# A change to a kernel

A Trainium2 kernel in Tile for eight cores. Each change is traced through the code before it is run; then its result is given, and at the end why.

## The inputs

From the reference program:

~~~python
kernel_name = 'mk_conv_seq_d1_conv_nchw512_be1c3b'
_drawn_inputs = setup_float32
def setup_float32(seed: int = 0):
    np.random.seed(seed)
    _w = jnp.asarray
    def _rec_inputs():
        import jax
        import jax.numpy as jnp
        _gk = jax.random.key(0)
        x = 7.22e-05 + 1 * jax.random.normal(jax.random.fold_in(_gk, 1), (16, 512, 32, 32), jnp.float32)
        return x
    x = _rec_inputs()
    def _L0_conv_setup():
        import jax, jax.numpy as jnp
        import numpy as np
        EPS_W = 0.0001
        EPS_PIX = 1e-08
        B_CONTRIB = 0.3
        def normalize_weight(w, eps=EPS_W):
            O = w.shape[0]
            fan_in = w.size // O
            wf = w.reshape(O, fan_in)
            n = jnp.linalg.norm(wf, axis=1, keepdims=True)
            alpha = np.float32(np.sqrt(1.0 / fan_in, dtype=np.float32))
            return (wf / (eps + alpha * n)).reshape(w.shape)
        def pixnorm(x, eps=EPS_PIX):
            return x / jnp.sqrt(jnp.mean(x * x, axis=-1, keepdims=True) + eps)
        key = jax.random.key(0)
        k1, k2, k3 = jax.random.split(key, 3)
        B, C, H, W = (16, 512, 32, 32)
        x = jax.random.normal(k1, (B, C, H, W), dtype=jnp.float32)
        w_proj = jax.random.normal(k2, (3 * C, C, 1, 1), dtype=jnp.float32)
        w_out = jax.random.normal(k3, (C, C, 1, 1), dtype=jnp.float32)
        return {'x': x, 'w_proj': w_proj, 'w_out': w_out}
    _L0_conv_all = _L0_conv_setup()
    _L0_conv_in = {k: v for k, v in _L0_conv_all.items() if k in ('w_proj', 'w_out', )}
    del _L0_conv_all
    return {
        "x": x,
        "L0_conv_w_proj": _L0_conv_in["w_proj"],
        "L0_conv_w_out": _L0_conv_in["w_out"],
    }
def setup_float32(seed=0):
    import zlib
    import numpy as np
    out = dict(_drawn_inputs(seed))
    spreads = {}
    factors = {}
    for name, (base, spread) in spreads.items():
        noise = np.random.default_rng([zlib.crc32(name.encode()), seed]).standard_normal(out[name].shape)
        drawn = base * np.exp(spread * noise) if base else spread * noise
        out[name] = jnp.asarray(drawn.astype(out[name].dtype))
    for name, factor in factors.items():
        out[name] = (out[name] * factor).astype(out[name].dtype)
    return out
def setup_inputs():
    return {k: jnp.asarray(v).astype(jnp.bfloat16) for k, v in setup_float32(0).items()}
~~~

## The kernel

This version passes the check below.

~~~python
import heapq
import math
from collections import deque
from concourse import mybir, bass
from concourse.libnrt import PhysicalAddress, get_dma_mask_from_physical, logical_to_physical_core_id
from concourse.masks import make_identity
BF = mybir.dt.bfloat16
F32 = mybir.dt.float32
ACT = mybir.ActivationFunctionType
ALU = mybir.AluOpType
ET = mybir.EngineType
AX = mybir.AxisListType
NB, CT, NP, NQ, N = 2, 4, 4, 4, 1024
WIN, NST, NMM = 2, 2, 4
HOR, SLACK, BAL, YU, AU, AS, TU, VU, OU = 9.0, 1600.0, 5000.0, 2.2, 6.0, 0.4, 2.5, 1.6, 2.6
ORDER = [(0, p, q) for p in range(2) for q in range(NQ)]
ORDER += [(0, p, q) for p in range(2, NP) for q in range(2)]
ORDER += [(0, 2, 2), (0, 2, 3), (1, 0, 0), (0, 3, 2), (1, 1, 0), (0, 3, 3), (1, 0, 1), (1, 2, 0), (1, 3, 0)]
ORDER += [(1, p, 1) for p in range(1, NP)] + [(1, p, q) for q in range(2, NQ) for p in range(NP)]
EPS_W, EPS_PIX, B_C = 1e-4, 1e-8, 0.3
SAFE = 160.0
A_C = 1.0 - B_C
DIV = math.sqrt(A_C * A_C + B_C * B_C)
def input_shard_spec():
    return {"x": (("core_a", "core_b", "hbm"), None, None, None)}
def kernel(tc, ins, outs):
    nc = tc.nc
    x, wp, wo, out = ins["x"], ins["L0_conv_w_proj"], ins["L0_conv_w_out"], outs[0]
    PE, V, S, G = nc.tensor, nc.vector, nc.scalar, nc.gpsimd
    xv = x[:, :, :, :].rearrange("b (t p) h w -> b p t (h w)", p=128)
    ov = out[:, :, :, :].rearrange("b (t p) h w -> b t p (h w)", p=128)
    ovr = out[:, :, :, :].rearrange("(r b) c h w -> b r c (h w)", b=NB)
    wpv = wp[:, :, :, :].rearrange("(p e t d) c u v -> e d p t (c u v)", p=NP, e=2, t=3, d=64)
    wov = wo[:, :, :, :].rearrange("(t p) c u v -> p t (c u v)", p=128)
    events = [(0, 0, 4, 0, 512), (0, 0, 4, 512, 512), (1, 0, 4, 0, 256), (1, 0, 4, 256, 256), (1, 0, 4, 512, 256),
              (1, 0, 2, 768, 256), (1, 2, 2, 768, 256)]
    from contextlib import ExitStack
    with ExitStack() as es:
        pool = lambda name, bufs, **k: es.enter_context(tc.tile_pool(name=name, bufs=bufs, **k))
        cp = pool("const", 1)
        dp = pool("dram", 1, space=bass.MemoryType.DRAM)
        wk = pool("work", 3)
        qkp = pool("qk", 8)
        ppool = pool("probs", 4)
        ps_s = pool("ps_s", NST, space=bass.MemoryType.PSUM)
        ps_m = pool("ps_m", NMM, space=bass.MemoryType.PSUM)
        land = [dp.tile([7, nt, 128, nf], BF, name=f"land{i}") for i, (b, t0, nt, f0, nf) in enumerate(events)]
        ys = [cp.tile([128, nt, nf], BF, name=f"y{i}") for i, (b, t0, nt, f0, nf) in enumerate(events)]
        cc = es.enter_context(tc.collective(
            replica_groups=[list(range(8))], shared_outs=[l[:] for l in land], sems=len(events)))
        es.enter_context(tc.manual_schedule(engines={ET.PE, ET.Pool, ET.DVE, ET.Activation}))
        wr = cp.tile([128, NP, 3, 512], BF, name="wr")
        wor = cp.tile([128, CT, 512], BF, name="wor")
        xs = [cp.tile([128, CT, N], BF, name=f"x{b}") for b in range(NB)]
        for e, q in ((0, nc.sync), (1, nc.scalar)):
            q.dma_start(out=wr[e * 64:e * 64 + 64, 0], in_=wpv[e][:, 0])
        for f, q in ((0, nc.sync), (512, nc.scalar)):
            q.dma_start(out=xs[0][:, :, f:f + 512], in_=xv[0][:, :, f:f + 512])
        for p in range(1, NP):
            for e in range(2):
                nc.sync.dma_start(out=wr[e * 64:e * 64 + 64, p], in_=wpv[e][:, p])
        nc.sync.dma_start(out=wor[:], in_=wov)
        nc.sync.dma_start(out=xs[1][:], in_=xv[1])
        ident = cp.tile([128, 128], BF, name="ident")
        make_identity(nc, ident[:])
        epsc = cp.tile([128, 1], F32, name="epsc")
        G.memset(epsc[:], EPS_PIX)
        S.preload_act_table_set("natural_log_exp_and_others")
        warm = cp.tile([128, 512], BF, name="warm")
        V.memset(warm[:], 0.0)
        pw = ps_s.tile([128, 2, 2, 256], F32, name="st")
        for i in range(18):
            PE.matmul(pw[:, i % 2].rearrange("p a b -> p (a b)"), warm[:, 0:128], warm[:], start=True, stop=True)
        ev, seq = [], [0]
        free, ready = dict(ACT=0.0, DVE=0.0, POOL=0.0), dict(ACT=[], DVE=[], POOL=[])
        done, mm, nm = {}, [0.0] * NMM, [0]
        def push(t, chain):
            if chain:
                seq[0] += 1
                heapq.heappush(ev, (t, seq[0], chain))
        def drain_events(t):
            while True:
                best = (ev[0][0], "") if ev else (1e30, "")
                for eng, q in ready.items():
                    while q and q[0][3][0] is None:
                        heapq.heappop(q)
                    if q:
                        best = min(best, (max(free[eng], q[0][4]), eng)) if len(q) == 1 else \
                            min(best, (max(free[eng], min(z[4] for z in q)), eng))
                if best[0] > t:
                    return
                if best[1] == "":
                    t0, _, chain = heapq.heappop(ev)
                    opts, mark = chain[0][:2]
                    if isinstance(opts, (int, float)):
                        push(t0 + opts, chain[1:])
                        continue
                    prio = chain[0][2] if len(chain[0]) > 2 else 1
                    box = [chain]
                    for o in opts:
                        seq[0] += 1
                        heapq.heappush(ready[o[0]], (prio, seq[0], o, box, t0))
                    continue
                now, eng = best
                prio, _, (_, dur, emit), box, t0 = heapq.heappop(ready[eng])
                chain, box[0] = box[0], None
                e = free[eng] = max(now, t0) + dur
                emit()
                if chain[0][1] is not None:
                    chain[0][1](e)
                push(e + 60, chain[1:])
        def dn(*name):
            return lambda e: done.__setitem__(name, e + 100)
        def fr(*name):
            k = nm[0] % NMM
            nm[0] += 1
            mm[k] = 1e17
            def mark(e):
                mm[k] = e + 60
                if name:
                    done[name] = e + 100
            return mark
        wnorm = cp.tile([128, 16], F32, name="wnorm")
        wscale = cp.tile([128, 16], F32, name="wscale")
        wT = [cp.tile([128, CT, 384], BF, name=f"wT{p}") for p in range(NP)]
        woT = [cp.tile([128, CT, 128], BF, name=f"woT{c}") for c in range(CT)]
        def w_prep(srcs, col, mul, names, t0):
            n, left, ws_ = len(srcs), [len(srcs)], wscale[:, col:col + len(srcs)]
            def square(i, act):
                sq = wk.tile([128, 512], BF, name="wsa" if act else "wsv", bufs=1)
                acc = wnorm[:, col + i:col + i + 1]
                if act:
                    S.activation(sq[:], srcs[i], ACT.Square, accum_out=acc)
                else:
                    V.scalar_tensor_tensor(out=sq[:], in0=srcs[i], scalar=1.0, in1=srcs[i], op0=ALU.mult, op1=ALU.mult,
                                           accum_out=acc)
            def root():
                S.activation(ws_, wnorm[:, col:col + n], ACT.Ln)
                S.activation(ws_, ws_, ACT.Exp, scale=0.5)
            def inv():
                V.tensor_scalar(ws_, ws_, EPS_W * math.sqrt(512.0), 1.0 / mul, op0=ALU.add, op1=ALU.mult)
                V.reciprocal(ws_, ws_)
            def scale(i):
                scaled[names[i]] = wk.tile([128, 512], BF, name="ws", bufs=4)
                V.tensor_scalar(scaled[names[i]][:], srcs[i], wscale[:, col + i:col + i + 1], None, op0=ALU.mult)
            def last(e):
                left[0] -= 1
                if not left[0]:
                    push(e + 60, [([("ACT", 200, root)], None), ([("DVE", 200, inv)], None)] +
                         [([("DVE", 260, lambda i=i: scale(i))], dn("s", *names[i])) for i in range(n)])
            for i in range(n):
                push(t0, [([("ACT", 620, lambda i=i: square(i, True)), ("DVE", 600, lambda i=i: square(i, False))], last)])
        scaled = {}
        def w_transpose(name, dst):
            pt = ps_m.tile([128, CT, 128], BF, name="pt", tag="mm")
            for c in range(CT):
                PE.transpose(pt[:, c, :], scaled[name][:, c * 128:c * 128 + 128], ident[:])
            return [([("DVE", 331, lambda: V.tensor_copy(dst, pt[:])), ("ACT", 500, lambda: S.copy(dst, pt[:]))], fr(*name), 0)]
        safe = [cp.tile([128, 32], BF, name=f"safe{b}") for b in range(NB)]
        for b in range(NB):
            G.memset(safe[b][:], 1.0)
        ones = cp.tile([128, 128], BF, name="ones")
        G.memset(ones[:], 1.0)
        bad = [cp.tile([1, 1], mybir.dt.int32, name=f"bad{b}") for b in range(NB)]
        keep = [cp.tile([128, 1], mybir.dt.uint8, name=f"keep{b}") for b in range(NB)]
        bad_reg = {}
        def flag(b):
            pf = ps_m.tile([128, 32], F32, name="pf", tag="mm")
            PE.matmul(pf[:], ones[:], safe[b][:], start=True, stop=True)
            def low():
                lo = wk.tile([128, 1], F32, name="lo")
                V.tensor_reduce(lo[:], pf[:], axis=AX.X, op=ALU.min)
                V.tensor_scalar(bad[b][:], lo[0:1, :], 127.5, None, op0=ALU.is_lt)
                V.tensor_scalar(keep[b][:], lo[:], 127.5, None, op0=ALU.is_ge)
            return [([("DVE", 200, low)], fr("F", b), 0)]
        def load_flag(b):
            bad_reg[b] = nc.values_load(bad[b][0:1, 0:1], engines=[ET.PE, ET.Activation, ET.DVE, ET.Pool, ET.SP])
            done["FL", b] = 0.0
            return []
        def guard(b):
            with tc.If(bad_reg[b] > 0):
                st = ps_m.tile([128, 512], F32, name="st", tag="mm")
                with tc.For_i(0, 8) as it:
                    for p in range(NP):
                        attention_with_max(b, p, it * 128, st)
            done["G", b] = 0.0
            return [([("DVE", 300, lambda: None)], fr(), 0)]
        def attention_with_max(b, p, i0, st):
            qkT, ve = qkv[b, p]["qkT"], qkv[b, p]["ve"]
            of = wk.tile([128, 128], BF, name="of", bufs=1)
            qf = wk.tile([128, 128], BF, name="qf", bufs=1)
            V.tensor_copy(qf[:], qkT[:, 0, bass.ds(i0, 128)])
            for e in range(2):
                sl = slice(e * 64, e * 64 + 64)
                def rows(k):
                    PE.matmul(st[:], qf[sl, :], qkT[sl, 1, k * 512:k * 512 + 512], start=True, stop=True)
                mx = wk.tile([128, 8], F32, name="mx", bufs=1)
                for k in range(2):
                    rows(k)
                    V.tensor_reduce(mx[:, k:k + 1], st[:], axis=AX.X, op=ALU.max)
                V.tensor_tensor(mx[:, 2:3], mx[:, 0:1], mx[:, 1:2], op=ALU.max)
                V.tensor_scalar(mx[:, 3:4], mx[:, 2:3], -0.125, None, op0=ALU.mult)
                pr = wk.tile([128, 1024], BF, name="pr", bufs=1)
                prT = wk.tile([128, 2, 512], BF, name="prT", bufs=1)
                for k in range(2):
                    rows(k)
                    S.activation(pr[:, k * 512:k * 512 + 512], st[:], ACT.Exp, bias=mx[:, 3:4], scale=0.125,
                                 accum_out=mx[:, 4 + k:5 + k])
                for k in range(2):
                    for j in range(4):
                        PE.matmul(st[:, j * 128:j * 128 + 128], pr[:, k * 512 + j * 128:k * 512 + j * 128 + 128], ident[:],
                                  start=True, stop=True)
                    V.tensor_copy(prT[:, k, :], st[:])
                for j in range(8):
                    PE.matmul(st[:, 0:64], prT[:, j // 4, j % 4 * 128:j % 4 * 128 + 128], ve[:, j, e, 0:64],
                              start=j == 0, stop=j == 7)
                V.tensor_tensor(mx[:, 6:7], mx[:, 4:5], mx[:, 5:6], op=ALU.add)
                V.reciprocal(mx[:, 7:8], mx[:, 6:7])
                V.tensor_scalar(of[:, e * 64:e * 64 + 64], st[:, 0:64], mx[:, 7:8], None, op0=ALU.mult)
            PE.matmul(st[:, 0:128], of[:], ident[:], start=True, stop=True)
            V.tensor_copy(oT[b][:, p, bass.ds(i0, 128)], st[:, 0:128])
        qkv = {}
        def qkv_proj(b, p, t):
            if t == 0:
                d = dict(
                    raw=wk.tile([128, 8, 384], BF, name="raw"), ve=qkp.tile([128, 8, 2, 65], BF, name="ve"),
                    qkT=qkp.tile([128, 2, N], BF, name="qkT"), ms=wk.tile([128, 8, 6], F32, name="ms"),
                    r=wk.tile([128, 8, 6], BF, name="r"), qkn=wk.tile([128, 8, 256], BF, name="qkn", bufs=2))
                qkv[b, p] = d
                G.memset(d["ve"][:, :, :, 64:65], 1.0)
            d = qkv[b, p]
            raw, ms, r = d["raw"], d["ms"], d["r"]
            pm = ps_m.tile([128, 384], F32, name="pm", tag="mm")
            for c in range(CT):
                PE.matmul(pm[:], xs[b][:, c, t * 128:t * 128 + 128], wT[p][:, c, :], start=c == 0, stop=c == CT - 1)
            chain = [([("DVE", 465, lambda: V.tensor_copy(raw[:, t, :], pm[:])),
                       ("ACT", 500, lambda: S.copy(raw[:, t, :], pm[:]))], fr(), 0)]
            if t % 2:
                two = raw[:, t - 1:t + 1, :]
                sq = [None]
                def square(act):
                    sq[0] = wk.tile([128, 2, 384], BF, name="sq")
                    if act:
                        S.activation(sq[0][:], two, ACT.Square)
                    else:
                        G.tensor_tensor(sq[0][:], two, two, op=ALU.mult)
                chain.append(([("ACT", 750, lambda: square(True)), ("POOL", 1600, lambda: square(False))], None))
                chain.append(([("DVE", 865, lambda: V.tensor_reduce(
                    ms[:, t - 1:t + 1, :], sq[0][:].rearrange("p t (s d) -> p t s d", d=64), axis=AX.X, op=ALU.add))],
                    dn("R", b, p, t)))
            if t % 4 == 3:
                hs = slice(t - 3, t + 1)
                rw = raw[:, hs, :].rearrange("p t (s d) -> p t s d", d=64)
                def root():
                    ln = wk.tile([128, 4, 6], F32, name="ln")
                    S.activation(ln[:], ms[:, hs, :], ACT.Ln, bias=epsc[:, 0:1], scale=1.0 / 64)
                    S.activation(r[:, hs, :], ln[:], ACT.Exp, scale=-0.5)
                def check():
                    c1 = wk.tile([128, 8, 4], F32, name="c1")
                    c2 = wk.tile([128, 8, 4], BF, name="c2")
                    G.tensor_tensor(c1[:], ms[:, :, 0:4], r[:, :, 0:4], op=ALU.mult)
                    G.tensor_tensor(c1[:], c1[:], r[:, :, 0:4], op=ALU.mult)
                    G.tensor_scalar(c2[:], c1[:], SAFE, None, op0=ALU.is_le)
                    G.tensor_tensor(safe[b][:], safe[b][:], c2[:].rearrange("p t s -> p (t s)"), op=ALU.mult)
                def qk_(eng):
                    eng.tensor_tensor(d["qkn"][:, hs, :].rearrange("p t (s d) -> p t s d", d=64), rw[:, :, 0:4, :],
                                      r[:, hs, 0:4].unsqueeze(3).to_broadcast([128, 4, 4, 64]), op=ALU.mult)
                def v_():
                    G.tensor_tensor(d["ve"][:, hs, :, 0:64], rw[:, :, 4:6, :],
                                    r[:, hs, 4:6].unsqueeze(3).to_broadcast([128, 4, 2, 64]), op=ALU.mult)
                chain.append(([("ACT", 400, root)], None if t < 7 else lambda e: push(e + 60, [([("POOL", 500, check)], dn("C", b, p))])))
                chain.append(([("POOL", 1900, lambda: qk_(G)), ("DVE", 1140, lambda: qk_(V))], dn("A", b, p, t)))
                chain.append(([("POOL", 1000, v_)], dn("V", b, p, t // 4)))
            return chain
        def qkv_transpose(b, p, h):
            d = qkv[b, p]
            pt = ps_m.tile([128, 2, 512], BF, name="pt", tag="mm")
            for s_ in range(2):
                for i in range(4):
                    PE.transpose(pt[:, s_, i * 128:i * 128 + 128], d["qkn"][:, h * 4 + i, s_ * 128:s_ * 128 + 128], ident[:])
            return [([("DVE", 600, lambda: V.tensor_copy(d["qkT"][:, :, h * 512:h * 512 + 512], pt[:])),
                  ("ACT", 960, lambda: S.copy(d["qkT"][:, :, h * 512:h * 512 + 512], pt[:]))], fr("T", b, p, h), 0)]
        probs = {}
        def scores(u, jj):
            b, p, q = u
            if jj == 0:
                probs[u] = ppool.tile([128, 4, 2, 2, 256], BF, name="P")
            qkT = qkv[b, p]["qkT"]
            st = ps_s.tile([128, 2, 2, 256], F32, name="st")
            for k in range(2):
                j = 2 * jj + k
                for e in range(2):
                    sl = slice(e * 64, e * 64 + 64)
                    PE.matmul(st[:, e, k, :], qkT[sl, 1, j * 128:j * 128 + 128], qkT[sl, 0, q * 256:q * 256 + 256],
                              start=True, stop=True)
            return st
        def exps(u, jj, st):
            S.activation(probs[u][:, jj], st[:], ACT.Exp, scale=0.125)
        oall = {}
        oT = [cp.tile([128, NP, N], BF, name=f"oT{b}") for b in range(NB)]
        po_ = {}
        def av(u, j0=0, j1=8):
            b, p, q = u
            P, ve = probs[u], qkv[b, p]["ve"]
            if j0 == 0:
                po_[u] = ps_m.tile([128, 2, 2, 65], F32, name="po", tag="mm"), fr("AV", u)
            po, mark = po_[u]
            for e in range(2):
                for i in range(2):
                    for j in range(j0, j1):
                        PE.matmul(po[:, i, e, :], P[:, j // 2, e, j % 2, i * 128:i * 128 + 128], ve[:, j, e, :],
                                  start=(j == 0 if j1 - j0 == 8 else j == e == i == 0),
                                  stop=(j == 7 if j1 - j0 == 8 else j == 7 and e == i == 1))
            if j1 < 8:
                return []
            def norm():
                oall[u] = wk.tile([128, 2, 2, 64], BF, name="oall", bufs=5)
                rl = wk.tile([128, 2, 2], F32, name="rl")
                V.reciprocal(rl[:], po[:, :, :, 64])
                V.tensor_tensor(oall[u][:], po[:, :, :, 0:64], rl[:].unsqueeze(3).to_broadcast([128, 2, 2, 64]), op=ALU.mult)
            return [([("DVE", 450, norm)], mark, 0)]
        def o_transpose(us):
            pt = ps_m.tile([128, len(us), 256], BF, name="pt", tag="mm")
            for k, u in enumerate(us):
                for i in range(2):
                    PE.transpose(pt[:, k, i * 128:i * 128 + 128], oall[u][:, i].rearrange("p e d -> p (e d)"), ident[:])
            b, p, q = us[0]
            if len(us) == 1:
                dst, src = oT[b][:, p, q * 256:q * 256 + 256], pt[:, 0, :]
            elif us[1][2] == q:
                dst, src = oT[b][:, p:p + 2, q * 256:q * 256 + 256], pt[:]
            else:
                dst, src = oT[b][:, p, q * 256:q * 256 + 512].rearrange("p (a f) -> p a f", a=2), pt[:]
            m = fr()
            def mark(e):
                m(e)
                for u in us:
                    done["OT", u] = e + 100
            if ("G", b) in done:
                return [([("DVE", 70 + 270 * len(us), lambda: V.copy_predicated(
                    dst, keep[b][:].unsqueeze(2).to_broadcast([128, len(us), 256]) if len(us) > 1 else
                    keep[b][:].to_broadcast([128, 256]), src))], mark, 0)]
            return [([("DVE", 70 + 131 * len(us), lambda: V.tensor_copy(dst, src)),
                      ("ACT", 130 + 215 * len(us), lambda: S.copy(dst, src))], mark, 0)]
        pm_ = {}
        def out_proj(b, q, ch, p0=0, p1=NP):
            if p0 == 0:
                pm_[b, q, ch] = ps_m.tile([128, 2, 256], F32, name="pm", tag="mm"), fr("Y", b, q, ch)
            pm, mark = pm_[b, q, ch]
            for c in range(2):
                for p in range(p0, p1):
                    PE.matmul(pm[:, c, :], woT[2 * ch + c][:, p, :], oT[b][:, p, q * 256:q * 256 + 256], start=p == 0 and (p1 - p0 == NP or c == 0),
                              stop=p == NP - 1 and (p1 - p0 == NP or c == 1))
            if p1 < NP:
                return []
            for n, (eb, t0, nt, f0, nf) in enumerate(events):
                if eb == b and t0 <= 2 * ch < t0 + nt and f0 <= q * 256 < f0 + nf:
                    break
            dst = ys[n][:, 2 * ch - t0:2 * ch - t0 + 2, q * 256 - f0:q * 256 - f0 + 256]
            def res():
                V.scalar_tensor_tensor(out=dst, in0=xs[b][:, 2 * ch:2 * ch + 2, q * 256:q * 256 + 256], scalar=A_C / DIV,
                                       in1=pm[:], op0=ALU.mult, op1=ALU.add)
            chain = [([("DVE", 598, res)], mark, 0)]
            if 2 * ch + 2 == t0 + nt and q * 256 + 256 == f0 + nf:
                m0 = mark
                chain[0] = (chain[0][0], lambda e: (m0(e), print("EVENT", n, e, flush=True)), 0)
                if n < len(events) - 2:
                    chain.append(([("POOL", 500, lambda: send(n))], None))
                    chain.append((8500 if n < 2 else 5500, None))
                    chain.append(([("POOL", 500, lambda: receive(n))], None))
                elif n == len(events) - 1:
                    chain.append(([("POOL", 500, last_pieces)], None))
            return chain
        first = [True]
        def store_own(n, q):
            b, t0, nt, f0, nf = events[n]
            q.dma_start(out=ov[b, t0:t0 + nt, :, f0:f0 + nf].rearrange("t p f -> p t f"), in_=ys[n][:])
        def store_others(n, q, arm):
            b, t0, nt, f0, nf = events[n]
            ld, sem = land[n], cc.sems[n]
            tot = 0
            for rr in range(1, 8):
                ph = logical_to_physical_core_id(arm.logical + rr, 0)
                tot += get_dma_mask_from_physical(ph, arm.pa.phys).bit_count()
            cc.wait_inc(sem, tot, acquire=[ld[:]])
            q.dma_start(out=ovr[b, 1:8, t0 * 128:(t0 + nt) * 128, f0:f0 + nf], in_=ld.rearrange("r t p f -> r (t p) f"))
        def remote(n, arm):
            r = arm.logical % 8
            pa = PhysicalAddress.from_phys(logical_to_physical_core_id(arm.logical - r, 0))
            mask = get_dma_mask_from_physical(arm.pa.phys, pa.phys)
            cc.remote_dma(land[n][r - 1].rearrange("t p f -> p t f"), ys[n][:], remote_sem=cc.sems[n],
                          pid=pa.pnc, routing_id=pa.rid, dma_engine_mask=mask)
        def send(n):
            for arm in tc.SwitchCoreId([ET.Pool, ET.SP], n=128):
                if arm.logical % 8 == 0:
                    if first[0]:
                        cc.wait_entry_barrier(synchronizes=[land[n][:]])
                    store_own(n, nc.sync)
                else:
                    remote(n, arm)
            first[0] = False
        def receive(n):
            for arm in tc.SwitchCoreId([ET.Pool, ET.SP], n=128):
                if arm.logical % 8 == 0:
                    store_others(n, nc.sync, arm)
        def last_pieces():
            n = len(events) - 2
            for arm in tc.SwitchCoreId([ET.Pool, ET.SP, ET.Activation], n=128):
                if arm.logical % 8 == 0:
                    store_own(n, nc.sync)
                    store_own(n + 1, nc.scalar)
                    store_others(n, nc.sync, arm)
                    store_others(n + 1, nc.scalar, arm)
                else:
                    remote(n, arm)
                    remote(n + 1, arm)
        units = ORDER
        pos = {u: n for n, u in enumerate(units)}
        first_use = {}
        for n, (b, p, q) in enumerate(units):
            first_use.setdefault((b, p), n)
        work = []
        def add(urg, cost, needs, name, emit):
            work.append((urg, len(work), cost, needs, name, emit))
        for (b, p), n in first_use.items():
            if b == 0:
                for t in range(3):
                    add(n - 8.0, 264, [("s", "w", p, t)], ("w", p, t),
                        lambda p=p, t=t: w_transpose(("w", p, t), wT[p][:, :, t * 128:t * 128 + 128]))
            for t in range(8):
                add(n - AU + AS * t - 9 * (n == 0), 790, [("w", p, t) for t in range(3)], ("A", b, p, t),
                    lambda b=b, p=p, t=t: qkv_proj(b, p, t))
            for h in range(2):
                add(n - TU - 9 * (n == 0), 528, [("A", b, p, 4 * h + 3)], ("T", b, p, h), lambda b=b, p=p, h=h: qkv_transpose(b, p, h))
        for c in range(CT):
            add(13, 264, [("s", "wo", c)], ("wo", c), lambda c=c: w_transpose(("wo", c), woT[c][:]))
        end = units[-1]
        for n, u in enumerate(units):
            b, p, q = u
            need = [("V", b, p, 0), ("V", b, p, 1)]
            if u == end:
                add(n + 1.5, 792, [("P3", u)] + need, ("AVA", u), lambda u=u: av(u, 0, 6))
                add(n + 1.6, 264, [("P", u)], ("AVB", u), lambda u=u: av(u, 6, 8))
            else:
                add(n + VU, 1056, [("P", u)] + need, ("AV", u), lambda u=u: av(u))
        pairs = [[(0, p, q), (0, p, q + 1)] for p in range(NP) for q in (0, 2)]
        pairs += [[(1, p, q), (1, p + 1, q)] for q in range(NQ) for p in (0, 2)]
        pairs[-1:] = [[u] for u in pairs[-1]]
        for us in pairs:
            add(max(pos[u] for u in us) + OU, 132 * len(us), [("AV", u) for u in us], ("OT", us), lambda us=us: o_transpose(us))
        for b in range(NB):
            first_y = min(max(pos[b, p, q] for p in range(NP)) for q in range(NQ))
            add(first_y - 1, 60, [("C", b, p) for p in range(NP)], ("F", b), lambda b=b: flag(b))
            add(first_y - 0.5, 100, [("F", b)], ("FL", b), lambda b=b: load_flag(b))
            add(first_y + YU - 0.3, 1800, [("FL", b)], ("G", b), lambda b=b: guard(b))
        for b in range(NB):
            for q in range(NQ):
                last = max(pos[b, p, q] for p in range(NP))
                for ch in range(2):
                    w = [("wo", c) for c in range(2 * ch, 2 * ch + 2)]
                    f = lambda *a, b=b, q=q, ch=ch: out_proj(b, q, ch, *a)
                    if (b, q) == (1, NQ - 1):
                        add(last + 1.55, 788, [("G", b)] + [("OT", (b, p, q)) for p in range(NP - 1)] + w, ("YA", b, q, ch), lambda f=f: f(0, NP - 1))
                        add(last + 3.2, 263, [("OT", (b, NP - 1, q))], ("YB", b, q, ch), lambda f=f: f(NP - 1, NP))
                    else:
                        add(last + YU, 1050, [("G", b)] + [("OT", (b, p, q)) for p in range(NP)] + w, ("Y", b, q, ch), f)
        work.sort(key=lambda w: w[:2])
        st_free, ns, backlog, act_end = [0.0] * NST, 0, [0], [0.0]
        tiles = deque((u, jj) for u in units for jj in range(4))
        for p, t0 in enumerate((4100.0, 8000.0, 22000.0, 40000.0)):
            w_prep([wr[:, p, t_, :] for t_ in range(3)], 3 * p, 1.0, [("w", p, t_) for t_ in range(3)], t0)
        w_prep([wor[:, c, :] for c in range(CT)], 12, B_C / DIV, [("wo", c) for c in range(CT)], 55000.0)
        t = 5000.0
        while work or tiles:
            drain_events(t)
            cur = pos[tiles[0][0]] if tiles else 99
            def start(need):
                return max([done.get(z, 1e18) for z in need], default=0.0)
            def pick(t, cur):
                for i, w in enumerate(work):
                    if w[0] > cur + HOR:
                        break
                    if start(w[3]) <= t and (w[4][0] in ("AVB", "YB", "FL") or mm[nm[0] % NMM] <= t):
                        return i
                return None
            if tiles:
                n, tl = 0, list(tiles)[:WIN]
                for i, (u, jj) in enumerate(tl):
                    b, p, q = u
                    need = [("T", b, p, 0), ("T", b, p, 1)]
                    if jj == 0 and pos[u] >= 4:
                        need.append(("AV", units[pos[u] - 4]))
                    if start(need) <= t and st_free[(ns + i) % NST] <= t + 108:
                        n += 1
                    else:
                        break
                hungry = max(act_end[0] - t, 0) + 904 * backlog[0] < SLACK
                rem = sum(w[2] for w in work) + (263 + 108) * len(tiles)
                want = min(len(tl), WIN if rem > 904 * len(tiles) + BAL else 1)
                if n >= want and (hungry or pick(t, cur) is None):
                    t += 108
                    for i in range(n):
                        u, jj = tiles.popleft()
                        print("MODEL", 4, t, "S", u, jj, flush=True)
                        st = scores(u, jj)
                        t += 263
                        backlog[0] += 1
                        def mark(e, u=u, jj=jj, k=ns % NST):
                            st_free[k] = e + 100
                            backlog[0] -= 1
                            act_end[0] = e
                            if jj >= 2:
                                done["P3" if jj == 2 else "P", u] = e + 150
                        st_free[ns % NST] = 1e17
                        ns += 1
                        push(t + 150, [([("ACT", 904, lambda u=u, jj=jj, st=st: exps(u, jj, st))], mark, 0)])
                    t += 108
                    continue
            best = pick(t, cur)
            if best is None:
                t += 25
                if t > 1e6:
                    raise RuntimeError(f"no work can start: {[w[4] for w in work[:8]]} {tiles}")
                continue
            urg, _, cost, needs, name, emit = work.pop(best)
            print("MODEL", dict(w=4, wo=4, A=4, T=8, AV=32, AVA=24, AVB=8, F=1, FL=0, G=0, OT=2 * (len(name[1]) if name[0] == "OT" else 0), Y=8, YA=6, YB=2)[name[0]], t, name, flush=True)
            t += cost
            push(t + 60, emit())
        drain_events(1e9)
~~~

## The check

Each version is built for the chip and then run in the instruction-level simulator with its race detector on. The run must end, and the outputs must be finite and agree with the reference within bounds. A version can fail by a data race, a semaphore race, a deadlock, NaN or inf, wrong values, a read of memory that it has not written, or a refusal by the build. The simulator fills memory that was never written with NaN and refuses most reads of bytes that still belong to an earlier tile. Tile gives a tile its slot at its first write; tiles of one tag take their slots in the order in which the code first writes them, while other ready work may be reordered; a deadlock over slots is found when the kernel is built.

## Change 1, to the kernel above

~~~diff
--- before.py
+++ after.py
@@ -12,11 +12,13 @@
 AX = mybir.AxisListType
 NB, CT, NP, NQ, N = 2, 4, 4, 4, 1024
 WIN, NST, NMM = 2, 2, 4
-HOR, SLACK, BAL, YU, AU, AS, TU, VU, OU = 9.0, 1600.0, 5000.0, 2.2, 6.0, 0.4, 2.5, 1.6, 2.6
-ORDER = [(0, p, q) for p in range(2) for q in range(NQ)]
-ORDER += [(0, p, q) for p in range(2, NP) for q in range(2)]
-ORDER += [(0, 2, 2), (0, 2, 3), (1, 0, 0), (0, 3, 2), (1, 1, 0), (0, 3, 3), (1, 0, 1), (1, 2, 0), (1, 3, 0)]
-ORDER += [(1, p, 1) for p in range(1, NP)] + [(1, p, q) for q in range(2, NQ) for p in range(NP)]
+HOR, SLACK, BAL, YU, AU, AS, TU, VU, OU = 27.642, 5324.478, 6888.829, -2.886, 7.161, 0.208, 8.467, 0.782, -6.806
+ORDER = [
+    (0, 0, 0), (0, 0, 1), (1, 0, 0), (0, 0, 2), (0, 1, 0), (0, 2, 1), (0, 1, 2), (0, 2, 3),
+    (0, 0, 3), (1, 1, 1), (0, 1, 1), (0, 2, 0), (0, 3, 1), (0, 3, 0), (0, 1, 3), (0, 3, 3),
+    (1, 1, 0), (0, 3, 2), (0, 2, 2), (1, 2, 0), (1, 2, 1), (1, 0, 1), (1, 3, 1), (1, 3, 0),
+    (1, 2, 2), (1, 3, 2), (1, 0, 2), (1, 1, 2), (1, 0, 3), (1, 1, 3), (1, 2, 3), (1, 3, 3),
+]
 EPS_W, EPS_PIX, B_C = 1e-4, 1e-8, 0.3
 SAFE = 160.0
 A_C = 1.0 - B_C
~~~

### Trace

1. The hunks.
   - Hunk 1 alters the pacing numbers: HOR 27.642, SLACK 5324, BAL 6889, YU -2.886, AU 7.161, AS 0.208, TU 8.467, VU 0.782, OU -6.806. They set urgencies in `work` and hence emission order. No tile, tag or shape changes.
   - Hunk 2 replaces ORDER with an interleaved list. It feeds `units`, `pos`, `first_use`, the `probs` rotation, the lifetime of `oall`, and the order of out_proj and sends.

2. Is ORDER complete? Image 0 has p0 at 0,1,3,8; p1 at 4,10,6,14; p2 at 11,5,18,7; p3 at 13,12,17,15 (q0 to q3). Image 1 has p0 at 2,21,26,28; p1 at 16,9,27,29; p2 at 19,20,24,30; p3 at 23,22,25,31. That is 32 distinct units. `units[-1]` is (1,3,3), which `pairs[-1:]` and the YA/YB split still expect. Closed.

3. `ppool` has 4 bufs. `need.append(("AV", units[pos[u] - 4]))` holds unit n's scores until the AV of n-4 is done, so P is safe by position. `qkp` has 8 bufs for 8 (b,p) pairs. Closed.

4. `qkn` has 2 bufs. T's urgency n-8.467 lies below A's n-7.161, and T needs `("A", b, p, 4*h+3)`, so a T becomes the preferred job once ready. No overrun shows from these lines alone.

5. `oall` is the next rotation: `wk.tile([128, 2, 2, 64], BF, name="oall", bufs=5)`, created in `norm` for each AV. Its only reader is `o_transpose(us)`, which needs `[("AV", u) for u in us]`, both members. Are more than five ever live? For image 0 the pairs are (0,p,0)+(0,p,1) and (0,p,2)+(0,p,3); for image 1 they are (1,0,q)+(1,1,q) and (1,2,q)+(1,3,q).

6. Running the AVs in position order:
   - 0 and 1: (0,0,0), (0,0,1) pair up and can be transposed; both slots come free.
   - 2: (1,0,0) live, partner (1,1,0) at 16. Count 1.
   - 3: (0,0,2), partner at 8. Count 2.
   - 4: (0,1,0), partner at 10. Count 3.
   - 5: (0,2,1), partner at 11. Count 4.
   - 6: (0,1,2), partner at 14. Count 5.
   - 7: (0,2,3), partner at 18. Count 6.

   The norm at 7 finds all five slots held by tiles whose readers do not yet exist. The earliest release is the transpose of (0,0,2)+(0,0,3), which needs the norm of position 8.

7. Can that norm go round? DVE is in `tc.manual_schedule(engines={ET.PE, ET.Pool, ET.DVE, ET.Activation})`, so the emitted order stands, and the Trainium skill says VectorE is strict FIFO. The norm of 8 sits behind the blocked norm of 7. The Python model does not see this: its DVE chain `("DVE", 450, norm)` has no slot test, so it marks AV done and emits onward. The real order is a cycle.

8. Could AV 8 be emitted before AV 7? AV urgency is n+0.782 and `pick` takes the lowest startable one, so only a late V of (0,2) could swap them. Then 2,3,4,6,8 come first and (0,0,2)+(0,0,3) frees, but 5, 7 and 9 follow: (1,0,0), (0,1,0), (0,1,2), (0,2,1), (0,2,3), (1,1,1) again make six. Only a further inversion, 10 before 9, would escape. The old order kept partners adjacent or few apart, so five sufficed.

9. Output order. `first_y` for image 0: q maxima are 13, 12, 18, 15. Y urgencies are therefore 9.114 for q1 and 10.114 for q0. Both become ready on the same (0,3,0)+(0,3,1) transpose, so q1 goes first. `q * 256 + 256 == f0 + nf` with ch 1 then attaches `send(0)` to q1's chain, while q0's half of `ys[0]` has later PE jobs of 1050 each. `send` reads `ys[n][:]`, half unwritten. Likewise q3 (15) is urged before q2 (18), though they share their pairs. This is a second fault, of the unwritten-read kind.

10. Guard: `guard(b)` reads all qkT, while needs name only FL, from C. T has urgency 3.533 for (0,3) against G's 8.814, so T is preferred once its A is done; an open margin, not needed for the verdict.

11. Weighing: the `oall` cycle arises at the eighth AV and shows when slots are resolved at build, ahead of any simulated read. The premature send would need a run. Forecast: a deadlock over the five `oall` slots, with the read of unwritten `ys` behind it.

Verdict before the run: it deadlocks (chance of passing: 3 in 100).

### Result

The version deadlocked.

~~~text
concourse.bass_interp.DeadlockException: Deadlock detected!
Tile oall_1502 (needed by I-1505, InstTensorTensor from kernel.py::322) is waiting for a slot of tag 'oall' (without tag= or offset=, a tile's tag is its name) of pool 'work' (bufs=5); all of that tag's slots are held by oall_1023, oall_1125, oall_1209, oall_1350, oall_1439.
If the tiles on a line above must be live at the same time, raise bufs= for their tag or give some of them another tag.
Core 0, ins I-1512, InstTensorTensor from kernel.py::268 deadlocked waiting for instruction I-1505, InstTensorTensor from kernel.py::322 to start in instruction I-1512
Core 0, ins I-1550, InstMatmult from kernel.py::282 deadlocked waiting for instruction I-1512, InstTensorTensor from kernel.py::268 to complete in instruction I-1550
Core 0, ins I-1551, InstMatmult from kernel.py::282 deadlocked waiting for instruction I-1512, InstTensorTensor from kernel.py::268 to complete in instruction I-1551
Core 0, ins I-1551, InstMatmult from kernel.py::282 deadlocked waiting for instruction I-1550, InstMatmult from kernel.py::282 to start in instruction I-1551
Core 0, ins I-1552, InstMatmult from kernel.py::282 deadlocked waiting for instruction I-1551, InstMatmult from kernel.py::282 to start in instruction I-1552
Core 0, ins I-1553, InstMatmult from kernel.py::282 deadlocked waiting for instruction
~~~

## Trying a fix

Steps 6 and 7 found it: oall_1502, needed by I-1505, is the sixth live tile; oall_1023 to oall_1439 hold bufs=5, and I-1512 queues behind it. Distant pairs must be transposed singly. The patch also mends step 9's send and step 10's guard.

~~~diff
--- before.py
+++ after.py
@@ -315,4 +315,5 @@
                                   stop=(j == 7 if j1 - j0 == 8 else j == 7 and e == i == 1))
             if j1 < 8:
+                done["AVA", u] = 0.0
                 return []
             def norm():
@@ -346,4 +347,5 @@
                       ("ACT", 130 + 215 * len(us), lambda: S.copy(dst, src))], mark, 0)]
         pm_ = {}
+        owed = [nt * nf // 512 for b, t0, nt, f0, nf in events]
         def out_proj(b, q, ch, p0=0, p1=NP):
             if p0 == 0:
@@ -355,4 +357,5 @@
                               stop=p == NP - 1 and (p1 - p0 == NP or c == 1))
             if p1 < NP:
+                done["YA", b, q, ch] = 0.0
                 return []
             for n, (eb, t0, nt, f0, nf) in enumerate(events):
@@ -364,5 +367,6 @@
                                        in1=pm[:], op0=ALU.mult, op1=ALU.add)
             chain = [([("DVE", 598, res)], mark, 0)]
-            if 2 * ch + 2 == t0 + nt and q * 256 + 256 == f0 + nf:
+            owed[n] -= 1
+            if not owed[n]:
                 m0 = mark
                 chain[0] = (chain[0][0], lambda e: (m0(e), print("EVENT", n, e, flush=True)), 0)
@@ -443,9 +447,10 @@
             if u == end:
                 add(n + 1.5, 792, [("P3", u)] + need, ("AVA", u), lambda u=u: av(u, 0, 6))
-                add(n + 1.6, 264, [("P", u)], ("AVB", u), lambda u=u: av(u, 6, 8))
+                add(n + 1.6, 264, [("P", u), ("AVA", u)], ("AVB", u), lambda u=u: av(u, 6, 8))
             else:
                 add(n + VU, 1056, [("P", u)] + need, ("AV", u), lambda u=u: av(u))
         pairs = [[(0, p, q), (0, p, q + 1)] for p in range(NP) for q in (0, 2)]
         pairs += [[(1, p, q), (1, p + 1, q)] for q in range(NQ) for p in (0, 2)]
+        pairs = [g for us in pairs for g in ([us] if abs(pos[us[0]] - pos[us[1]]) < 3 else [[u] for u in us])]
         pairs[-1:] = [[u] for u in pairs[-1]]
         for us in pairs:
@@ -455,5 +460,6 @@
             add(first_y - 1, 60, [("C", b, p) for p in range(NP)], ("F", b), lambda b=b: flag(b))
             add(first_y - 0.5, 100, [("F", b)], ("FL", b), lambda b=b: load_flag(b))
-            add(first_y + YU - 0.3, 1800, [("FL", b)], ("G", b), lambda b=b: guard(b))
+            add(first_y + YU - 0.3, 1800, [("FL", b)] + [(k, b, p, h) for k in "TV" for p in range(NP) for h in range(2)],
+                ("G", b), lambda b=b: guard(b))
         for b in range(NB):
             for q in range(NQ):
@@ -464,5 +470,5 @@
                     if (b, q) == (1, NQ - 1):
                         add(last + 1.55, 788, [("G", b)] + [("OT", (b, p, q)) for p in range(NP - 1)] + w, ("YA", b, q, ch), lambda f=f: f(0, NP - 1))
-                        add(last + 3.2, 263, [("OT", (b, NP - 1, q))], ("YB", b, q, ch), lambda f=f: f(NP - 1, NP))
+                        add(last + 3.2, 263, [("OT", (b, NP - 1, q)), ("YA", b, q, ch)], ("YB", b, q, ch), lambda f=f: f(NP - 1, NP))
                     else:
                         add(last + YU, 1050, [("G", b)] + [("OT", (b, p, q)) for p in range(NP)] + w, ("Y", b, q, ch), f)
~~~

A pair now shares a transpose only when its positions differ by at most two, so about four oall tiles can be live and five slots suffice without more SBUF, which is nearly full. A send leaves only after its last piece. The guard waits for every qkT and ve, and the split jobs run in order. The remaining risk is a hidden fault later in the emission, such as a ws, raw or qkn slot that the wide horizon overruns. Chance of passing: 74 in 100.

The patched version passed the check.

The run confirms that the patched version builds and passes, though it was not run on a chip. The patch cures the fault and gives up eight shared transposes. "must be transposed singly" is too strong: more slots could also do, if SBUF, which is nearly full, were first freed for them. No hunk of the patch was tested alone. `last_pieces` still hangs on event 6's count alone, and `o_transpose` chooses its plain copy before that copy is emitted, perhaps after the guard.

## Why change 1 failed

The message gives the rule: a tag has `bufs=5` slots, and a further tile waits for one to be released. The code adds that an `oall` tile is released by its transpose, and that DVE keeps its emitted order under `manual_schedule`, so a partner's norm cannot pass a blocked one. The first kernel's ORDER kept partners at most three positions apart, which protected the same line.

On a chip. The build stops while the instructions are being ordered, so no program exists and nothing reaches a chip.

The trace in hindsight. The forecast was right. Steps 5 to 7 decided it: pair-bound readers, six live tiles, and a DVE order that cannot step past the blocked norm. The result confirms the tag, the count of five and the blocked DVE queue, but not which units held the slots.

Step 8 is false in "Only a further inversion, 10 before 9, would escape". With positions 2, 4, 5, 6 and 7 live, the norm of 10 is itself the sixth tile; it would have to come before one of those norms, such as 7. Even then, if 9 keeps its place before 11, the norm of 11 is a sixth tile beside those of 2, 5, 6, 7 and 9.

Step 9's second fault, `send(0)` attached to q1 before q0's half of `ys[0]`, never showed in a run. The patched version counts the pieces of each event instead, and no run tested that hunk alone. Step 4 stays open. Step 10's margin is closed in the patched version by the added needs of `guard`, but no run showed that it was ever overrun.

Two earlier steps are loose, without effect on the verdict. Step 1 says that all the numbers set urgencies, but HOR, SLACK and BAL set none: they limit `pick` and decide when scores are emitted. It also counts two hunks where the diff has one. Step 5 says that `o_transpose` needs both members, but `pairs[-1:] = [[u] for u in pairs[-1]]` splits the last pair, so (1,2,3) and (1,3,3) each go alone.

To carry over. When a change reorders units whose tiles are released only in pairs, count the tiles live at each position against that tag's `bufs`, in the order in which the code first writes them: the releasing partner's tile, of the same tag, cannot pass a blocked first write.
